# A change to a kernel

A Trainium2 kernel in raw Bass. Each change is traced through the code before it is run; then its result is given, and at the end why.

## The kernel

This version passes the check below. Parts that the changes do not touch are left out, as marked.

~~~python
import concourse.bass as bass
from concourse import mybir
from contextlib import ExitStack
def spectral_attention_mix(
    nc, x, adj, W1, b1, W2, b2, g_w, g_b, th_w, th_b, ph_w, ph_b,
    wo_w, wo_b, bn_gamma, bn_beta, bn_mean, bn_var, l1_bias, out,
):
    F32 = mybir.dt.float32
    ALU = mybir.AluOpType
    ACT = mybir.ActivationFunctionType
    AX = mybir.AxisListType
    B, N, D = x.shape
    H = W1.shape[1]
    C = g_w.shape[0]
    M = D // 2
    KC = D // 128
    MC = M // 128
    NA = N + 1
    EPS = 1e-5
    STEPS = N - 2
    HALF = N // 2
    F = 8
# ... lines 23 to 30 left out
    with ctx:
        def sb(name, shape):
            return ctx.enter_context(nc.sbuf_tensor(name, shape, F32))
        def sem(name):
            return ctx.enter_context(nc.semaphore(name))
        bank = [ctx.enter_context(nc.psum_tensor(f"bank{i}", [128, 512], F32)) for i in range(8)]
        ones = sb("ones", [128, 128])
        ident = sb("ident", [128, 128])
        ident15 = sb("ident15", [128, 128])
        after = sb("after", [128, 2 * N + 1])
        spike = sb("spike", [128, 2 * N + 1])
        below = sb("below", [128, N])
# ... lines 43 to 45 left out
        half = sb("half", [128, 2])
        adj_s = sb("adj_s", [N, N])
        w1_s = sb("w1_s", [128, KC, H])
        w2_s = sb("w2_s", [H, D])
        b2_s = sb("b2_s", [N, D])
        b1_s = sb("b1_s", [H, 1])
# ... lines 52 to 59 left out
        mixW = sb("mixW", [NA, N])
        U = sb("U", [N, N])
# ... lines 62 to 70 stand in the diff
        g_s = sb("g_s", [C, M])
        q_s = sb("q_s", [NA, M])
        Vg = sb("Vg", [128, 2, MC * N])
        p2 = sb("p2", [128, 2, KC, M])
        pT = sb("pT", [128, MC, D])
        mx = sb("mx", [128, 2, KC])
        nmx = sb("nmx", [128, 2, KC])
        rsum = sb("rsum", [128, 2, KC])
        rinv = sb("rinv", [128, 2, KC])
        xp = sb("xp", [N, 2, D])
        hp = sb("hp", [NA, 2, D])
        o2 = sb("o2", [N, 2, D])
        st1 = sb("st1", [N, 2, 6])
# ... lines 84 to 105 stand in the diff
        ne2r = sb("ne2r", [N, N])
        DD = sb("DD", [N, N, 2])
        Dl = sb("Dl", [N, HALF, 2, F])
        Qt = sb("Qt", [N, HALF, 2, F])
        rq = sb("rq", [N, 2, F])
        lam = sb("lam", [N, F])
        cnt = sb("cnt", [N, F])
        spread = sb("spread", [N, F, N])
# ... lines 114 to 123 left out
        S = sb("S", [N, N])
        QT = sb("QT", [N, N])
# ... lines 126 to 131 left out
        const = sem("const")
        v = sem("v")
# ... lines 134 to 146 stand in the diff
        hT_ready = sem("hT_ready")
        P_done = sem("P_done")
        P_ready = sem("P_ready")
        h1_done = sem("h1_done")
        h1_ready = sem("h1_ready")
# ... lines 152 to 170 left out
        st1_done = sem("st1_done")
        mv1_ready = sem("mv1_ready")
        nm1_ready = sem("nm1_ready")
        st2_done = sem("st2_done")
        mv2_ready = sem("mv2_ready")
        nm2_ready = sem("nm2_ready")
# ... lines 177 to 182 left out
        U4 = 4
# ... lines 184 to 186 left out
        class Batch:
            def __init__(self, j, n):
                self.j, self.n = j, n
            def exists(self):
                return self.j is not None or 0 <= self.n < B
            def plus(self, k):
                return Batch(self.j, self.n + k)
            def count(self, times=1, more=0):
                whole = times * (self.n + 1) + more
                return whole if self.j is None else self.j * (U4 * times) + whole
            def turn(self, slots, by=16):
                whole = by * (self.n // slots + 1)
# ... lines 199 to 208 stand in the diff
                for u in range(U4):
                    body(Batch(j, FIRST + u))
# ... lines 211 to 219 stand in the diff
            at = {"base": 0, "n": 0, "i": None, "per": 0}
            def here():
                if at["i"] is None:
                    return at["base"] + at["n"]
                return at["i"] * at["per"] + (at["base"] + at["n"])
            def step(ins):
                at["n"] += 1
                ins.then_inc(v, 1)
            def link(ins):
                step(ins)
                dve.wait_ge(v, here())
            def settle():
                dve.wait_ge(v, here())
            def looped(count, per, body):
                start = at["base"] + at["n"]
                with dve.Fori(0, count) as i:
                    at.update(base=start, n=0, i=i, per=per)
                    body(i)
                    assert at["n"] == per, (at["n"], per)
                at.update(base=start + count * per, n=0, i=None, per=0)
            def ttr(out_, a, b, acc, first=0.0):
                return dve.tensor_tensor_reduce(out=out_, in0=a, in1=b, scale=1.0, scalar=first,
                                                op0=ALU.mult, op1=ALU.add, accum_out=acc)
            def stt(out_, a, s_, b, op0, op1):
                return dve.scalar_tensor_tensor(out=out_, in0=a, scalar=s_, in1=b, op0=op0, op1=op1)
            def c1(k, w=1):
                return sc[:, k:k + w]
            I_N = ident[0:N, 0:N]
# ... lines 248 to 255 stand in the diff
            dve.tensor_scalar(c1(13), nodes[:, 4:5], EPS, None, ALU.add).then_inc(pow_in, 1)
            step(dve.tensor_reduce(c1(4), adj_s[:, :], AX.X, ALU.add))
            dve.wait_ge(pe, 3)
            step(dve.tensor_reduce(c1(5), AT, AX.X, ALU.add))
            step(ttr(junk[:, :], adj_s[:, :], I_N, c1(6)))
            dve.tensor_copy(gwT[:, :], bank[4][0:NA, 0:C])
            step(dve.tensor_copy(phT[:, :], bank[5][0:NA, 0:C]))
            link(dve.tensor_tensor(tb[:, :], adj_s[:, :], AT, op=ALU.add))
            link(dve.tensor_scalar(tb[:, :], tb[:, :], 0.5, None, ALU.mult))
# ... lines 265 to 271 stand in the diff
            link(dve.tensor_tensor(c1(15), nodes[:, 1:2], c1(14), op=ALU.mult))
            step(dve.tensor_scalar(wos[:, :], wo_s[:, :], c1(15), None, ALU.mult))
            link(dve.tensor_tensor(c1(16), nodes[:, 0:1], nodes[:, 3:4], op=ALU.subtract))
            step(stt(IB[:, N:NA], c1(16), c1(15), nodes[:, 2:3], ALU.mult, ALU.add))
# ... lines 276 to 323 stand in the diff
            link(dve.tensor_scalar(ne2[:, :], ne2[:, :], 1e-20, -1.0, ALU.max, ALU.mult))
            link(dve.tensor_copy(ne2r[:, 0:N - 1], ne2[:, 0:N - 1][:, ::-1]))
            STEP, LOW = c1(22), c1(23)
            def sturm_counts():
                step(dve.tensor_tensor(
                    Dl[:, :, :, :].rearrange("p i s f -> p (i s) f"),
                    DD[:, 0:HALF, :].rearrange("p i s -> p (i s)").unsqueeze(2).broadcast_to([N, N, F]),
                    lam[:, :].unsqueeze(1).broadcast_to([N, N, F]), op=ALU.subtract))
                settle()
                link(dve.tensor_copy(Qt[:, 0, :, :], Dl[:, 0, :, :]))
                for i in range(1, HALF):
                    link(dve.reciprocal(rq[:, :, :], Qt[:, i - 1, :, :]))
                    step(stt(Qt[:, i, 0, :], rq[:, 0, :], ne2[:, i - 1:i], Dl[:, i, 0, :], ALU.mult, ALU.add))
                    link(stt(Qt[:, i, 1, :], rq[:, 1, :], ne2[:, N - 1 - i:N - i], Dl[:, i, 1, :], ALU.mult, ALU.add))
                link(dve.reciprocal(rq[:, 0, :], Qt[:, HALF - 1, 0, :]))
                link(stt(Qt[:, HALF - 1, 1, :], rq[:, 0, :], ne2[:, HALF - 1:HALF], Qt[:, HALF - 1, 1, :], ALU.mult, ALU.add))
# ... lines 340 to 343 left out
            link(dve.tensor_tensor(spread[:, :, :], ident[0:N, 0:N].unsqueeze(1).broadcast_to([N, F, N]),
                                   cnt[:, :].unsqueeze(2).broadcast_to([N, F, N]), op=ALU.mult))
            mark['spread'] = here()
# ... lines 347 to 353 stand in the diff
            step(dve.tensor_scalar(LOW, c1(26), GRID, LO, ALU.mult, ALU.add))
            link(dve.memset(STEP, GRID / F))
            def refine(p):
                settle()
                link(dve.tensor_scalar(lam[:, :], fvec[0:N, :], STEP, LOW, ALU.mult, ALU.add))
                sturm_counts()
                link(dve.tensor_scalar(cnt[:, :], cnt[:, :], jcol[0:N, :], 0.0, ALU.is_le, ALU.add, accum_out=c1(24)))
                link(stt(LOW, c1(24), STEP, LOW, ALU.mult, ALU.add))
                step(dve.tensor_scalar(STEP, STEP, 1.0 / F, None, ALU.mult))
# ... lines 363 to 401 left out
            ttr(junk[:, :], z[:, :], z[:, :], c1(18)).then_inc(pow_in, 1)
            dve.wait_ge(powed, 3)
# ... lines 404 to 442 left out
            for k, q in ((2, 0), (6, 2)):
                link(dve.tensor_tensor(c1(33), quarters[:, q:q + 1], quarters[:, q + 1:q + 2], op=ALU.is_ge))
                choose(c1(34), c1(33), cut(10, k - 1), cut(10, k + 1))
                choose(cut(10, k), cut(6, k), cut(7, k), c1(34))
            link(dve.tensor_tensor(c1(33), k7[:, 9, 0:1], k7[:, 9, 1:2], op=ALU.is_ge))
            choose(c1(34), c1(33), cut(10, 2), cut(10, 6))
            choose(c1(35), cut(6, 4), cut(7, 4), c1(34))
            link(dve.tensor_scalar(z[:, :], z[:, :], c1(35), None, ALU.mult))
# ... lines 451 to 457 stand in the diff
            step(dve.tensor_copy(UT0[:, :], bank[3][0:N, 0:N]))
            mark['u0'] = here()
            dve.wait_ge(pe, 9)
            step(stt(NSw[:, :], bank[0][0:N, 0:N], -0.5, ident15[0:N, 0:N], ALU.mult, ALU.add))
            mark['ns'] = here()
            dve.wait_ge(pe, 10)
            step(dve.tensor_copy(U[:, :], bank[1][0:N, 0:N]))
            step(dve.tensor_tensor(UTI[0:N, :], I_N, bank[2][0:N, 0:N], op=ALU.add))
            mark['u'] = here()
# ... lines 467 to 472 left out
            def norm_stats(b, src, st, mv, st_done, mv_ready):
                dve.bn_stats(st[:, b.n % 2, :], src).then_inc(st_done, 1)
                dve.wait_ge(st_done, b.count())
                dve.memset(sc[:, 36:37], 0.0)
                dve.bn_aggr(mv[:, b.n % 2, :], st[:, b.n % 2, :]).then_inc(mv_ready, 1)
            def pool_pairs(b, src, dst, done, pooled, used):
                dve.wait_ge(done, b.count())
                wait(dve, used, b.count(more=-1))
                dve.tensor_reduce(dst[:, :], src[0:C, :].rearrange("p (m two) -> p m two", two=2),
                                  AX.X, ALU.max).then_inc(pooled, 1)
            def row_max(b, k):
# ... lines 484 to 486 left out
                                  AX.X, ALU.max).then_inc(mx_ready, 1)
                dve.wait_ge(mx_ready, b.count(2, k - 1))
# ... lines 489 to 495 stand in the diff
                    dve.reciprocal(rinv[:, s, :], rsum[:, s, :]).then_inc(inv_ready, 1)
                    dve.wait_ge(inv_ready, c.count())
                    for k in range(KC):
                        last = dve.tensor_scalar(p2[:, s, k, :], p2[:, s, k, :], rinv[:, s, k:k + 1], None, ALU.mult)
                    last.then_inc(p_ready2, 1)
                if b.exists():
                    pool_pairs(b, bank[0], phi, phi_done, phi_pooled, q_done)
                    pool_pairs(b, bank[1], g_s, g_done, g_pooled, vg_done)
                if d.exists():
                    s = d.n % 2
                    dve.wait_ge(mix_done, d.count())
# ... lines 507 to 516 stand in the diff
                    norm_stats(c, xp[:, c.n % 2, :], st2, mv2, st2_done, mv2_ready)
                if b.exists():
                    row_max(b, 0)
                if a.exists():
                    dve.wait_ge(x2_done, a.count())
                    dve.tensor_tensor(x2a[0:N, a.n % 4, :], bank[1][0:N, :], b2_s[:, :], op=ALU.add).then_inc(x2_ready, 1)
                if b.exists():
                    row_max(b, 1)
            steps(dve, vector_step)
        @block.sync
        def _(sp):
            def load(dst, src):
                sp.dma_start(dst, src).then_inc(loaded, 16)
# ... lines 530 to 535 left out
            for dst, w, bias in ((gwb, g_w, g_b), (phb, ph_w, ph_b), (thb, th_w, th_b)):
                load(dst[:, 0:N], w)
                load(dst[:, N:NA], column(bias))
            load(w1_s[:, :, :], W1.rearrange("(k p) h -> p k h", p=128))
            load(w2_s[:, :], W2)
            load(b1_s[:, :], column(b1))
            load(b2_s[:, :], b2.partition_broadcast(N))
            for i in range(2):
# ... lines 544 to 549 stand in the diff
                c, d = a.plus(-2), a.plus(-3)
                if d.exists():
                    sp.wait_ge(out_added, d.count())
                    sp.dma_start(d.of(out), o2[:, d.n % 2, :]).then_inc(out_saved[d.n % 2], 16)
                if c.exists() and a.plus(2).exists():
                    sp.wait_ge(xp_ready, c.count())
                    load_x(a.plus(2))
            steps(sp, transfer_step)
            for i in range(2):
                sp.wait_ge(out_saved[i], 16 * (B // 2))
        @block.gpsimd
        def _(pool):
            pool.memset(ones[:, :], 1.0).then_inc(const, 1)
            pool.memset(half[:, 0:1], 0.5).then_inc(const, 1)
            pool.memset(half[:, 1:2], -0.5).then_inc(const, 1)
            pool.memset(mixW[:, :], 1.0).then_inc(const, 1)
# ... lines 566 to 571 stand in the diff
            pool.memset(spike[:, :], 0.0).then_inc(const0, 1)
            pool.memset(below[:, :], 1.0).then_inc(const0, 1)
            pool.wait_ge(const0, 5)
            pool.affine_select(out=ident[:, :], in_=ident[:, :], compare_op=ALU.not_equal, fill=1.0,
                               base=0, pattern=[[-1, 128]], channel_multiplier=1).then_inc(const, 1)
            pool.affine_select(out=ident15[:, :], in_=ident15[:, :], compare_op=ALU.not_equal, fill=1.5,
                               base=0, pattern=[[-1, 128]], channel_multiplier=1).then_inc(const, 1)
            pool.affine_select(out=after[:, :], in_=after[:, :], compare_op=ALU.is_ge, fill=0.0,
                               base=-N - 1, pattern=[[1, 2 * N + 1]], channel_multiplier=0).then_inc(const, 1)
            pool.affine_select(out=spike[:, :], in_=spike[:, :], compare_op=ALU.not_equal, fill=1.0,
                               base=-N - 1, pattern=[[1, 2 * N + 1]], channel_multiplier=0).then_inc(const, 1)
            pool.affine_select(out=below[:, :], in_=below[:, :], compare_op=ALU.is_gt, fill=0.0,
                               base=0, pattern=[[-1, N]], channel_multiplier=1).then_inc(const, 1)
            for dst, first, pattern, mult in ((jcol, 0, [[0, 1]], 1), (grid, 1, [[1, F]], F), (fvec, 1, [[1, F]], 0)):
                pool.iota(dst[:, :], pattern=pattern, base=first, channel_multiplier=mult,
                          allow_small_or_imprecise_dtypes=True).then_inc(const, 1)
            def power(dst, src, e, n, counted):
                pool.wait_ge(pow_in, n)
                pool.tensor_tensor(out=dst, in0=src, in1=half[0:N, e:e + 1], op=ALU.pow).then_inc(counted, 1)
# ... lines 591 to 640 stand in the diff
                        wait(act, r_done, c.count(more=-1))
                        act.activation(pT[:, m, :], bank[4 + m][:, :], ACT.Copy).then_inc(pT_ready, 1)
                if b.exists():
                    act.wait_ge(q_done, b.count())
                    wait(act, f_done, b.count(2, -2))
# ... lines 646 to 661 stand in the diff
                        if k % 2 == 0:
                            act.wait_ge(nmax_ready, b.count(2, k // 2 - 1))
                        ins = act.activation(p2[:, s, k, :], bank[4 + k // 2][:, k % 2 * M:(k % 2 + 1) * M], ACT.Exp,
                                             bias=nmx[:, s, k:k + 1], accum_out=rsum[:, s, k:k + 1])
                        if k % 2:
                            ins.then_inc(exp_done, 1)
                if c.exists():
                    wait(act, mix_done, c.count(more=-2))
                    normalised(c, hp[0:N, c.n % 2, :], xp[:, c.n % 2, :], ln2, nm2_ready, hp_ready)
            steps(act, scalar_step)
        @block.tensor
        def _(te):
            def mm(dst, lhsT, rhs):
                return te.matmul(dst, lhsT, rhs, start=True, stop=True)
            te.wait_ge(const, CONSTS)
            te.wait_ge(loaded, 16 * LOADS)
            te.transpose(bank[0][0:N, 0:N], adj_s[:, :], ident[0:N, 0:N]).then_inc(pe, 1)
            te.transpose(bank[4][0:NA, 0:C], gwb[:, :], ident[:, :]).then_inc(pe, 1)
# ... lines 680 to 705 stand in the diff
            te.wait_ge(v, mark['u0'])
            mm(bank[0][0:N, 0:N], U0[:, :], U0[:, :]).then_inc(pe, 1)
            te.wait_ge(v, mark['ns'])
            mm(bank[1][0:N, 0:N], UT0[:, :], NSw[:, :])
            mm(bank[2][0:N, 0:N], NSw[:, :], UT0[:, :]).then_inc(pe, 1)
            te.wait_ge(v, mark['u'])
            mm(bank[3][0:NA, 0:N], IB[:, :], UTI[0:N, :])
            mm(bank[0][0:C, 0:N], wos[:, :], UTI[0:N, :]).then_inc(pe, 1)
# ... lines 714 to 725 stand in the diff
                    mm(bank[1][0:C, :], gwT[:, :], x2a[:, b.n % 4, :]).then_inc(g_done, 1)
                if d.exists():
                    te.wait_ge(hp_ready, d.count())
                    wait(te, out_added, d.count(more=-1))
                    mm(bank[7][0:N, :], mixW[:, :], hp[:, d.n % 2, :]).then_inc(mix_done, 1)
                if c.exists():
                    te.wait_ge(p_ready2, c.count())
                    for m in range(MC):
                        for k in range(KC):
                            last = te.transpose(bank[4 + m][:, k * 128:(k + 1) * 128],
                                                p2[:, c.n % 2, k, m * 128:(m + 1) * 128], ident[:, :])
                        last.then_inc(pT_done, 1)
                if b.exists():
                    te.wait_ge(phi_pooled, b.count())
                    mm(bank[6][0:NA, 0:M], thb[:, :], phi[:, :]).then_inc(q_done, 1)
                    te.wait_ge(g_pooled, b.count())
                    wait(te, xp_ready, c.count(more=-1))
# ... lines 743 to 753 stand in the diff
                    for m in range(MC):
                        te.wait_ge(pT_ready, c.count(2, m - 1))
                        last = te.matmul(bank[3][0:N, :], Vg[:, c.n % 2, m * N:(m + 1) * N], pT[:, m, :], start=False, stop=m == MC - 1)
# ... lines 757 to 763 stand in the diff
                    last.then_inc(f_done, 1)
                if b.exists():
                    te.wait_ge(q_ready, b.count())
                    scores(0)
                if a.exists():
                    te.wait_ge(h1_ready, a.count())
# ... lines 770 to 776 stand in the diff
_OUTS = [((128, 120, 512), 'float32')]
# ... lines 778 to 794 left out
~~~

## The check

Each version is built for the chip and then run in the instruction-level simulator with its race detector on. The run must end, and the outputs must be finite and agree with the reference within bounds. A version can fail by a data race, a semaphore race, a deadlock, NaN or inf, wrong values, a read of memory that it has not written, or a refusal by the build. The simulator fills memory that was never written with NaN and refuses most reads of bytes that still belong to an earlier tile.

## Change 1, to the kernel above

~~~diff
--- before.py
+++ after.py
@@ -62,9 +62,11 @@
         UTI = sb("UTI", [NA, N])
         VT = sb("VT", [C, N])
         x4 = sb("x4", [N, 4, D])
+        xl = sb("xl", [N, 2, D])
         h2 = sb("h2", [N, 2, D])
-        hT = sb("hT", [128, KC * N])
-        P_s = sb("P_s", [N, H])
+        hT = sb("hT", [128, 2, KC * N])
+        P_all = sb("P_all", [N, B * H])
+        P_s = sb("P_s", [N, 2, H])
         h1T = sb("h1T", [H, N])
         x2a = sb("x2a", [NA, 4, D])
         phi = sb("phi", [C, M])
@@ -84,22 +86,30 @@
         st2 = sb("st2", [N, 2, 6])
         mv1 = sb("mv1", [N, 2, 2])
         mv2 = sb("mv2", [N, 2, 2])
-        ln1 = sb("ln1", [N, 2, 4])
+        ln1 = sb("ln1", [N, 2, 5])
+        sums = sb("sums", [N, 2, 2])
+        perD = sb("perD", [128, 2])
         ln2 = sb("ln2", [N, 2, 4])
         eps = sb("eps", [128, 1])
         neg1 = sb("neg1", [128, 1])
         A = sb("A", [N, N])
-        Q = sb("Q", [N, N])
         onehot = sb("onehot", [N, 2, N])
         masks = sb("masks", [N, 2, 2, N])
-        ar = sb("ar", [N, N])
+        ar = sb("ar", [N, 2, N])
+        lap = sb("lap", [N, N])
+        rn = sb("rn", [N, N])
         ub = sb("ub", [N, N])
+        r1 = sb("r1", [N, N])
+        c10 = sb("c10", [N, 2])
+        junk4 = sb("junk4", [N, N])
+        junk2 = sb("junk2", [N, N])
+        junk3 = sb("junk3", [N, N])
         tb = sb("tb", [N, N])
         junk = sb("junk", [N, N])
         A1 = sb("A1", [N, N])
         sc = sb("sc", [N, 40])
         acol = sb("acol", [N, 1])
-        ucol = sb("ucol", [N, 1])
+        ucol = sb("ucol", [N, 2])
         Db = sb("Db", [N, N])
         Eb = sb("Eb", [N, N])
         ne2 = sb("ne2", [N, N])
@@ -134,13 +144,25 @@
         pe = sem("pe")
         powed = sem("powed")
         pow_in = sem("pow_in")
-        row_ready = sem("row_ready")
         hot_ready = sem("hot_ready")
         a_ready = sem("a_ready")
         norm2_ready = sem("norm2_ready")
         norm_ready = sem("norm_ready")
+        p_ready = sem("p_ready")
         u_ready = sem("u_ready")
-        p_ready = sem("p_ready")
+        qu_done = sem("qu_done")
+        Q_ready = sem("Q_ready")
+        row0_done = sem("row0_done")
+        t_done = sem("t_done")
+        sum_ready = sem("sum_ready")
+        mean_ready = sem("mean_ready")
+        ssq_ready = sem("ssq_ready")
+        r1_ready = sem("r1_ready")
+        r1_done = sem("r1_done")
+        masks_ready = sem("masks_ready")
+        acol_ready = sem("acol_ready")
+        P_kept = sem("P_kept")
+        xl_loaded = [sem(f"xl_loaded{i}") for i in range(2)]
         x_loaded = [sem(f"x_loaded{i}") for i in range(4)]
         h_ready = sem("h_ready")
         hT_done = sem("hT_done")
@@ -199,10 +221,12 @@
                 return whole if self.j is None else self.j * (U4 // slots * by) + whole
             def of(self, a):
                 return a[self.n] if self.j is None else a[bass.ds(self.j * U4 + self.n, 1)].rearrange("a n d -> (a n) d")
+        def arrived(t, s):
+            return (t - s) * 8 + 16
         def wait(eng, event, value):
             if not isinstance(value, int) or value > 0:
                 eng.wait_ge(event, value)
-        def steps(eng, body, first=-1):
+        def steps(eng, body, first=0):
             for s in range(first, FIRST):
                 body(Batch(None, s))
             with eng.Fori(0, TURNS) as j:
@@ -211,9 +235,9 @@
             for s in range(AFTER, LAST):
                 body(Batch(None, s))
         block = ctx.enter_context(nc.Block())
-        CONSTS = 15
+        CONSTS = 17
         LOADS = 19
-        HH = 19
+        HH = 21
         mark = {}
         @block.vector
         def _(dve):
@@ -248,8 +272,7 @@
             AT = bank[0][0:N, 0:N]
             dve.wait_ge(const, CONSTS)
             dve.wait_ge(loaded, 16 * LOADS)
-            dve.memset(Eb[:, N - 1:N], 0.0)
-            dve.tensor_copy(Q[:, :], I_N)
+            dve.tensor_copy(QT[:, :], I_N)
             dve.memset(ra[:, :], 0.0)
             dve.memset(rb[:, :], 0.0)
             step(dve.tensor_tensor(mixW[0:N, :], adj_s[:, :], adj_s[:, :], op=ALU.mult))
@@ -265,7 +288,7 @@
             link(dve.tensor_tensor(c1(7), c1(4), c1(5), op=ALU.add))
             dve.tensor_tensor(c1(8), c1(7), c1(6), op=ALU.subtract).then_inc(pow_in, 1)
             dve.wait_ge(pow_in, 2)
-            link(stt(ar[:, :], I_N, c1(8), tb[:, :], ALU.mult, ALU.subtract))
+            link(stt(lap[:, :], I_N, c1(8), tb[:, :], ALU.mult, ALU.subtract))
             dve.wait_ge(powed, 2)
             link(dve.tensor_scalar(junk[:, :], I_N, c1(9), None, ALU.mult))
             mark['diag'] = here()
@@ -276,48 +299,80 @@
             step(dve.tensor_copy(IB[:, 0:N], I_N))
             dve.wait_ge(pe, 4)
             settle()
-            stt(A[:, :], ar[:, :], c1(9), bank[1][0:N, 0:N], ALU.mult, ALU.mult).then_inc(a_ready, 1)
+            stt(A[:, :], lap[:, :], c1(9), bank[1][0:N, 0:N], ALU.mult, ALU.mult).then_inc(a_ready, 1)
             dve.wait_ge(a_ready, 1)
+            def take_row(k, s, src):
+                dve.wait_ge(masks_ready, k + 1)
+                link(dve.tensor_tensor(ar[:, s, :], src, masks[:, s, 0, :], op=ALU.mult))
+                ttr(junk[:, :], ar[:, s, :], ar[:, s, :], c1(s), 1e-30).then_inc(norm2_ready, 1)
+                ttr(junk2[:, :], ar[:, s, :], I_N, acol[:, :]).then_inc(acol_ready, 1)
+            def update_Q(k, s, first=False):
+                if not first:
+                    dve.wait_ge(Q_ready, k)
+                dve.wait_ge(qu_done, k + 1)
+                stt(QT[:, :], bank[1][0:N, 0:N], c10[:, s:s + 1], QT[:, :], ALU.mult, ALU.add).then_inc(Q_ready, 1)
+            def reflect(k, s, first):
+                Aa, a, u = bank[3][0:N, 0:N], ar[:, s, :], ub[:, :]
+                alpha = ar[:, s, bass.ds(k + 1, 1)]
+                settle()
+                step(dve.tensor_scalar(c1(2), alpha, 0.0, 2.0, ALU.is_ge, ALU.mult))
+                settle()
+                dve.wait_ge(p_ready, k + 1)
+                step(ttr(junk3[:, :], Aa, a, c1(6)))
+                step(dve.tensor_scalar(c1(22), Aa[:, bass.ds(k + 1, 1)], 2.0, None, ALU.mult))
+                dve.wait_ge(norm_ready, k + 1)
+                link(stt(c1(3), c1(2), -1.0, c1(5), ALU.add, ALU.mult))
+                dve.wait_ge(r1_ready, k + 1)
+                step(stt(c1(4), alpha, c1(3), c1(s), ALU.mult, ALU.add))
+                step(stt(c1(23), r1[:, bass.ds(k + 1, 1)], c1(3), c1(22), ALU.mult, ALU.add))
+                pair = here()
+                step(stt(u, masks[:, s, 1, :], c1(3), a, ALU.mult, ALU.add))
+                dve.wait_ge(v, pair)
+                step(dve.reciprocal(c1(7), c1(4)))
+                step(stt(c1(24), c1(23), c1(3), c1(6), ALU.mult, ALU.add))
+                pair = here()
+                step(stt(tb[:, :], r1[:, :], c1(3), Aa, ALU.mult, ALU.add))
+                stt(ucol[:, s:s + 1], onehot[:, 1 - s, 0:1], c1(3), acol[:, :], ALU.mult, ALU.add).then_inc(u_ready, 1)
+                dve.wait_ge(v, pair)
+                link(dve.tensor_scalar(c1(8), c1(24), c1(7), 0.5, ALU.mult, ALU.mult))
+                step(stt(tb[:, :], u, c1(8), tb[:, :], ALU.mult, ALU.subtract))
+                step(dve.tensor_scalar(c1(9), ub[:, bass.ds(k + 1, 1)], c1(7), None, ALU.mult))
+                settle()
+                step(stt(rn[:, :], tb[:, :], c1(9), r1[:, :], ALU.mult, ALU.add))
+                step(dve.tensor_scalar(c1(10), tb[:, bass.ds(k + 1, 1)], c1(7), None, ALU.mult))
+                settle()
+                step(stt(rn[:, :], u, c1(10), rn[:, :], ALU.mult, ALU.add))
+                step(ttr(junk4[:, :], tb[:, :], I_N, c1(11)))
+                settle()
+                take_row(k + 1, 1 - s, rn[:, :])
+                dve.wait_ge(u_ready, k + 1)
+                step(dve.tensor_scalar(c10[:, s:s + 1], ucol[:, s:s + 1], c1(7), -1.0, ALU.mult, ALU.mult))
+                step(dve.tensor_scalar(c1(12), c1(11), c1(7), None, ALU.mult))
+                settle()
+                link(stt(A1[:, :], tb[:, :], c10[:, s:s + 1], A[:, :], ALU.mult, ALU.subtract))
+                stt(A[:, :], u, c1(12), A1[:, :], ALU.mult, ALU.subtract).then_inc(a_ready, 1)
+                if not first:
+                    update_Q(k - 1, 1 - s, isinstance(k, int))
+            dve.wait_ge(row0_done, 1)
+            take_row(0, 0, bank[0][0:N, 0:N])
+            reflect(0, 0, True)
+            reflect(1, 1, False)
             start = at["base"] + at["n"]
-            with dve.Fori(0, STEPS, 2) as i:
-                at.update(base=start, n=0, i=i, per=HH)
+            with dve.Fori(2, STEPS - 1, 2) as i:
                 for s in range(2):
-                    at["base"], at["n"] = start + s * HH, 0
-                    R = bank[s][0:N, 0:N]
-                    k = i + s
-                    dve.wait_ge(row_ready, k + 1)
-                    link(dve.tensor_tensor(ar[:, :], R, masks[:, s, 0, :], op=ALU.mult))
-                    ttr(junk[:, :], ar[:, :], ar[:, :], c1(0), 1e-30).then_inc(norm2_ready, 1)
-                    step(dve.tensor_copy(Db[:, bass.ds(k, 1)], R[:, bass.ds(k, 1)]))
-                    step(dve.tensor_tensor(acol[:, :], bank[s][0:N, N:N + 1], below[0:N, bass.ds(k, 1)], op=ALU.mult))
-                    link(dve.tensor_scalar(c1(2), ar[:, bass.ds(k + 1, 1)], 0.0, 2.0, ALU.is_ge, ALU.mult))
-                    dve.wait_ge(norm_ready, k + 1)
-                    link(stt(c1(3), c1(2), -1.0, c1(1), ALU.add, ALU.mult))
-                    stt(ucol[:, :], ident[0:N, bass.ds(k + 1, 1)], c1(3), acol[:, :], ALU.mult, ALU.add).then_inc(u_ready, 1)
-                    step(stt(ub[:, :], masks[:, s, 1, :], c1(3), ar[:, :], ALU.mult, ALU.add))
-                    step(dve.tensor_scalar(Eb[:, bass.ds(k, 1)], c1(3), -1.0, None, ALU.mult))
-                    link(stt(c1(4), ar[:, bass.ds(k + 1, 1)], c1(3), c1(0), ALU.mult, ALU.add))
-                    link(dve.reciprocal(c1(5), c1(4)))
-                    dve.wait_ge(u_ready, k + 1)
-                    step(dve.tensor_scalar(c1(10), ucol[:, :], c1(5), None, ALU.mult))
-                    dve.wait_ge(p_ready, k + 1)
-                    P = bank[2][0:N, 0:N]
-                    link(ttr(junk[:, :], P, ub[:, :], c1(6)))
-                    link(dve.tensor_scalar(c1(7), c1(6), c1(5), 0.5, ALU.mult, ALU.mult))
-                    step(stt(c1(11), ucol[:, :], c1(7), bank[3][0:N, 0:1], ALU.mult, ALU.subtract))
-                    link(stt(tb[:, :], ub[:, :], c1(7), P, ALU.mult, ALU.subtract))
-                    step(dve.tensor_scalar(c1(12), c1(11), c1(5), None, ALU.mult))
-                    link(stt(A1[:, :], tb[:, :], c1(10), A[:, :], ALU.mult, ALU.add))
-                    stt(A[:, :], ub[:, :], c1(12), A1[:, :], ALU.mult, ALU.add).then_inc(a_ready, 1)
-                    link(ttr(junk[:, :], Q[:, :], ub[:, :], c1(20)))
-                    link(dve.tensor_scalar(c1(21), c1(20), c1(5), -1.0, ALU.mult, ALU.mult))
-                    step(stt(Q[:, :], ub[:, :], c1(21), Q[:, :], ALU.mult, ALU.add))
+                    at.update(base=start + (s - 2) * HH, n=0, i=i, per=HH)
+                    reflect(i + s, s, False)
                     assert at["n"] == HH, at["n"]
-            at.update(base=start + STEPS * HH, n=0, i=None, per=0)
-            dve.wait_ge(row_ready, N)
-            step(dve.tensor_copy(Db[:, N - 2:N - 1], bank[0][0:N, N - 2:N - 1]))
-            step(dve.tensor_copy(Db[:, N - 1:N], bank[1][0:N, N - 1:N]))
-            link(dve.tensor_copy(Eb[:, N - 2:N - 1], bank[0][0:N, N - 1:N]))
+            at.update(base=start + (STEPS - 2) * HH, n=0, i=None, per=0)
+            settle()
+            update_Q(STEPS - 1, 1)
+            dve.wait_ge(a_ready, STEPS + 1)
+            step(dve.tensor_tensor(tb[:, :], A[:, :], I_N, op=ALU.mult))
+            step(dve.tensor_tensor(rn[:, :], A[:, :], ident[0:N, 1:N + 1], op=ALU.mult))
+            mark['tridiagonal'] = here()
+            dve.wait_ge(t_done, 1)
+            step(dve.tensor_copy(Db[:, :], bank[6][0:N, 0:N]))
+            link(dve.tensor_copy(Eb[:, :], bank[7][0:N, 0:N]))
             step(dve.tensor_copy(DD[:, :, 0], Db[:, :]))
             step(dve.tensor_copy(DD[:, :, 1], Db[:, ::-1]))
             link(dve.tensor_tensor(ne2[:, :], Eb[:, :], Eb[:, :], op=ALU.mult))
@@ -347,7 +402,7 @@
             for s in range(2):
                 dve.wait_ge(pe, 5 + s)
                 step(dve.tensor_scalar(spread[:, s * F // 2:(s + 1) * F // 2, :],
-                                       bank[4 + s][0:N, 0:F * N // 2].rearrange("p (f n) -> p f n", f=F // 2),
+                                       bank[6 + s][0:N, 0:F * N // 2].rearrange("p (f n) -> p f n", f=F // 2),
                                        jcol[0:N, :], 0.0, ALU.is_le, ALU.add, accum_out=c1(24 + s)))
             settle()
             link(dve.tensor_tensor(c1(26), c1(24), c1(25), op=ALU.add))
@@ -451,7 +506,6 @@
             mark['z'] = here()
             dve.wait_ge(pe, 7)
             step(dve.tensor_copy(S[:, :], bank[0][0:N, 0:N]))
-            step(dve.tensor_copy(QT[:, :], bank[1][0:N, 0:N]))
             mark['s'] = here()
             dve.wait_ge(pe, 8)
             step(dve.tensor_copy(U0[:, :], bank[2][0:N, 0:N]))
@@ -489,7 +543,7 @@
                 dve.tensor_scalar(nmx[:, s, 2 * k:2 * k + 2], mx[:, s, 2 * k:2 * k + 2], -1.0, None,
                                   ALU.mult).then_inc(nmax_ready, 1)
             def vector_step(a):
-                b, c, d, n = a.plus(-1), a.plus(-2), a.plus(-3), a.plus(1)
+                b, c, d = a.plus(-1), a.plus(-2), a.plus(-3)
                 if c.exists():
                     s = c.n % 2
                     dve.wait_ge(exp_done, c.count(2))
@@ -507,10 +561,8 @@
                     if d.j is not None or d.n >= 2:
                         dve.wait_ge(out_saved[s], d.plus(-2).turn(2))
                     dve.tensor_tensor(o2[:, s, :], bank[7][0:N, :], xp[:, s, :], op=ALU.add).then_inc(out_added, 1)
-                if n.exists():
-                    dve.wait_ge(x_loaded[n.n % 4], n.turn(4))
-                    norm_stats(n, x4[:, n.n % 4, :], st1, mv1, st1_done, mv1_ready)
                 if c.exists():
+                    dve.wait_ge(x_loaded[c.n % 4], c.turn(4))
                     dve.wait_ge(r_done, c.count())
                     dve.tensor_tensor(xp[:, c.n % 2, :], bank[3][0:N, :], x4[:, c.n % 4, :], op=ALU.add).then_inc(xp_ready, 1)
                     dve.wait_ge(xp_ready, c.count())
@@ -544,6 +596,12 @@
                 load(hp[N:NA, i, :], l1_bias.rearrange("(a n) -> a n", a=1))
             def load_x(b):
                 sp.dma_start(x4[:, b.n % 4, :], b.of(x)).then_inc(x_loaded[b.n % 4], 16)
+            for t in range(2):
+                sp.dma_start(xl[:, t, :], x[t]).then_inc(xl_loaded[t], 16)
+            with sp.Fori(2, B - 1, 2) as i:
+                for s in range(2):
+                    sp.wait_ge(h_ready, i + s - 1)
+                    sp.dma_start(xl[:, s, :], x[bass.ds(i + s, 1)].rearrange("a n d -> (a n) d")).then_inc(xl_loaded[s], 16)
             for i in range(4):
                 load_x(Batch(None, i))
             def transfer_step(a):
@@ -566,6 +624,8 @@
             pool.memset(x2a[:, :, :], 1.0).then_inc(const, 1)
             pool.memset(eps[:, :], EPS).then_inc(const, 1)
             pool.memset(neg1[:, :], -1.0).then_inc(const, 1)
+            pool.memset(perD[:, 0:1], 1.0 / D).then_inc(const, 1)
+            pool.memset(perD[:, 1:2], -1.0 / D).then_inc(const, 1)
             pool.memset(ident[:, :], 0.0).then_inc(const0, 1)
             pool.memset(ident15[:, :], 0.0).then_inc(const0, 1)
             pool.memset(after[:, :], 1.0).then_inc(const0, 1)
@@ -591,50 +651,115 @@
             pool.wait_ge(const, CONSTS)
             power(sc[:, 14:15], sc[:, 13:14], 1, 1, powed)
             power(sc[:, 9:10], sc[:, 8:9], 1, 2, powed)
-            with pool.Fori(0, STEPS) as i:
-                pool.wait_ge(norm2_ready, i + 1)
-                pool.tensor_tensor(out=sc[:, 1:2], in0=sc[:, 0:1], in1=half[0:N, 0:1], op=ALU.pow).then_inc(norm_ready, 1)
-            power(sc[:, 19:20], sc[:, 18:19], 1, 3, powed)
-            def norm_factors(b, mv, ln, mv_ready, nm_ready):
-                s = b.n % 2
-                pool.wait_ge(mv_ready, b.count())
+            def factors(s, n, mv, ln, nm_ready, nth):
                 pool.tensor_tensor(out=ln[:, s, 3:4], in0=mv[:, s, 0:1], in1=neg1[0:N, :], op=ALU.mult)
                 pool.tensor_tensor(out=ln[:, s, 0:1], in0=mv[:, s, 1:2], in1=eps[0:N, :], op=ALU.add).then_inc(nm_ready, 1)
-                pool.wait_ge(nm_ready, b.count(3, -2))
+                pool.wait_ge(nm_ready, nth(1))
                 pool.tensor_tensor(out=ln[:, s, 1:2], in0=ln[:, s, 0:1], in1=half[0:N, 1:2], op=ALU.pow).then_inc(nm_ready, 1)
-                pool.wait_ge(nm_ready, b.count(3, -1))
+                pool.wait_ge(nm_ready, nth(2))
                 pool.tensor_tensor(out=ln[:, s, 2:3], in0=ln[:, s, 3:4], in1=ln[:, s, 1:2], op=ALU.mult).then_inc(nm_ready, 1)
+            def root_and_factors(t, s):
+                pool.wait_ge(norm2_ready, t + 1)
+                pool.tensor_tensor(out=sc[:, 5:6], in0=sc[:, s:s + 1], in1=half[0:N, 0:1], op=ALU.pow).then_inc(norm_ready, 1)
+                batch_factors(t, s)
+            def batch_factors(t, s):
+                pool.wait_ge(sum_ready, t + 1)
+                pool.tensor_tensor(out=ln1[:, s, 3:4], in0=sums[:, s, 0:1], in1=perD[0:N, 1:2], op=ALU.mult).then_inc(mean_ready, 1)
+                pool.wait_ge(ssq_ready, t + 1)
+                pool.tensor_tensor(out=ln1[:, s, 0:1], in0=sums[:, s, 1:2], in1=perD[0:N, 0:1], op=ALU.mult).then_inc(nm1_ready, 1)
+                pool.wait_ge(nm1_ready, t * 4 + 1)
+                pool.tensor_tensor(out=ln1[:, s, 4:5], in0=ln1[:, s, 0:1], in1=eps[0:N, :], op=ALU.add).then_inc(nm1_ready, 1)
+                pool.wait_ge(nm1_ready, t * 4 + 2)
+                pool.tensor_tensor(out=ln1[:, s, 1:2], in0=ln1[:, s, 4:5], in1=half[0:N, 1:2], op=ALU.pow).then_inc(nm1_ready, 1)
+                pool.wait_ge(nm1_ready, t * 4 + 3)
+                pool.tensor_tensor(out=ln1[:, s, 2:3], in0=ln1[:, s, 3:4], in1=ln1[:, s, 1:2], op=ALU.mult).then_inc(nm1_ready, 1)
+            for t in range(2):
+                root_and_factors(t, t)
+            with pool.Fori(2, STEPS - 1, 2) as i:
+                for s in range(2):
+                    root_and_factors(i + s, s)
+            with pool.Fori(STEPS, B - 1, 2) as i:
+                for s in range(2):
+                    batch_factors(i + s, s)
+            power(sc[:, 19:20], sc[:, 18:19], 1, 3, powed)
             def factors_step(a):
-                if a.plus(1).exists():
-                    norm_factors(a.plus(1), mv1, ln1, mv1_ready, nm1_ready)
-                if a.plus(-2).exists():
-                    norm_factors(a.plus(-2), mv2, ln2, mv2_ready, nm2_ready)
+                c = a.plus(-2)
+                if c.exists():
+                    pool.wait_ge(mv2_ready, c.count())
+                    factors(c.n % 2, c, mv2, ln2, nm2_ready, lambda k: c.count(3, k - 3))
             steps(pool, factors_step)
         @block.scalar
         def _(act):
             act.preload_act_table(ACT.Exp)
             act.wait_ge(const, CONSTS)
-            def selectors(k, s):
+            def select_row(k, s):
+                act.activation(onehot[:, s, :], ident[0:N, bass.ds(k, 1)].broadcast_to([N, N]), ACT.Copy).then_inc(hot_ready, 1)
+            def select_entries(k, s):
                 act.activation(masks[:, s, 0, :], after[0:N, bass.ds(N - k, N)], ACT.Copy)
-                act.activation(masks[:, s, 1, :], spike[0:N, bass.ds(N - k, N)], ACT.Copy)
-                act.activation(onehot[:, s, :], ident[0:N, bass.ds(k, 1)].broadcast_to([N, N]), ACT.Copy).then_inc(hot_ready, 1)
+                act.activation(masks[:, s, 1, :], spike[0:N, bass.ds(N - k, N)], ACT.Copy).then_inc(masks_ready, 1)
+            def next_row(k):
+                act.wait_ge(r1_done, k + 1)
+                act.activation(r1[:, :], bank[2][0:N, 0:N], ACT.Copy).then_inc(r1_ready, 1)
+            def sum_batch(t, s):
+                act.wait_ge(xl_loaded[s], arrived(t, s))
+                act.activation(h2[:, s, :], xl[:, s, :], ACT.Copy, accum_out=sums[:, s, 0:1]).then_inc(sum_ready, 1)
+            def sum_squares(t, s):
+                act.wait_ge(mean_ready, t + 1)
+                act.activation(h2[:, s, :], xl[:, s, :], ACT.Square, bias=ln1[:, s, 3:4],
+                               accum_out=sums[:, s, 1:2]).then_inc(ssq_ready, 1)
+            def keep_product(t, s):
+                act.wait_ge(P_done, t + 1)
+                act.activation(P_all[:, bass.ds(t * H, H)], bank[5][0:N, 0:H], ACT.Copy).then_inc(P_kept, 1)
+            def keep_transpose(t, s):
+                act.wait_ge(hT_done, t + 1)
+                act.activation(hT[:, s, :], bank[4][:, 0:KC * N], ACT.Copy).then_inc(hT_ready, 1)
+            def normalise(t, s):
+                act.wait_ge(nm1_ready, t * 4 + 4)
+                act.activation(h2[:, s, :], xl[:, s, :], ACT.Relu, bias=ln1[:, s, 2:3], scale=ln1[:, s, 1:2]).then_inc(h_ready, 1)
+            def beside_step(k, s, product, transpose):
+                next_row(k)
+                select_row(k + 2, s)
+                if transpose:
+                    keep_transpose(k - 1, 1 - s)
+                sum_batch(k, s)
+                if product:
+                    keep_product(k - 2, s)
+                sum_squares(k, s)
+                act.wait_ge(u_ready, k + 1)
+                select_entries(k + 2, s)
+                normalise(k, s)
             for k in range(2):
-                selectors(k, k)
-            with act.Fori(2, N, 2) as i:
+                select_row(k, k)
+                select_entries(k, k)
+            beside_step(0, 0, False, False)
+            beside_step(1, 1, False, True)
+            with act.Fori(2, STEPS - 1, 2) as i:
                 for s in range(2):
-                    act.wait_ge(a_ready, i + s)
-                    selectors(i + s, s)
+                    beside_step(i + s, s, True, True)
+            with act.Fori(STEPS, B - 1, 2) as i:
+                for s in range(2):
+                    keep_transpose(i + s - 1, 1 - s)
+                    sum_batch(i + s, s)
+                    keep_product(i + s - 2, s)
+                    sum_squares(i + s, s)
+                    normalise(i + s, s)
+            keep_transpose(B - 1, 1)
+            keep_product(B - 2, 0)
+            keep_product(B - 1, 1)
             act.wait_ge(loaded, 16 * LOADS)
             def normalised(b, dst, src, ln, nm_ready, ready):
                 s = b.n % 2
                 act.wait_ge(nm_ready, b.count(3))
                 act.activation(dst, src, ACT.Relu, bias=ln[:, s, 2:3], scale=ln[:, s, 1:2]).then_inc(ready, 1)
+            def take_product(a):
+                if a.exists():
+                    wait(act, h1_done, a.count(more=-2))
+                    at = a.n * H if a.j is None else a.j * (U4 * H) + a.n * H
+                    act.activation(P_s[:, a.n % 2, :], P_all[:, bass.ds(at, H)], ACT.Copy).then_inc(P_ready, 1)
+            act.wait_ge(P_kept, B)
+            take_product(Batch(None, 0))
             def scalar_step(a):
                 b, c, n = a.plus(-1), a.plus(-2), a.plus(1)
-                if a.exists():
-                    act.wait_ge(hT_done, a.count())
-                    wait(act, P_done, a.count(more=-1))
-                    act.activation(hT[:, :], bank[2][:, 0:KC * N], ACT.Copy).then_inc(hT_ready, 1)
                 if c.exists():
                     for m in range(MC):
                         act.wait_ge(pT_done, c.count(2, m - 1))
@@ -646,16 +771,11 @@
                     act.activation(q_s[:, :], bank[6][0:NA, 0:M], ACT.Copy).then_inc(q_ready, 1)
                     act.wait_ge(vg_done, b.count())
                     act.activation(Vg[:, b.n % 2, :], bank[3][:, 0:MC * N], ACT.Copy).then_inc(vg_ready, 1)
-                if a.exists():
-                    act.wait_ge(P_done, a.count())
-                    wait(act, h1_done, a.count(more=-1))
-                    act.activation(P_s[:, :], bank[2][0:N, 0:H], ACT.Copy).then_inc(P_ready, 1)
-                if n.exists():
-                    normalised(n, h2[:, n.n % 2, :], x4[:, n.n % 4, :], ln1, nm1_ready, h_ready)
+                take_product(n)
                 if a.exists():
                     act.wait_ge(h1_done, a.count())
                     wait(act, x2_done, a.count(more=-1))
-                    act.activation(h1T[:, :], bank[2][0:H, H:H + N], ACT.Relu, bias=b1_s[:, :]).then_inc(h1_ready, 1)
+                    act.activation(h1T[:, :], bank[2][0:H, 0:N], ACT.Relu, bias=b1_s[:, :]).then_inc(h1_ready, 1)
                 if b.exists():
                     s = b.n % 2
                     for k in range(KC):
@@ -680,26 +800,61 @@
             te.transpose(bank[5][0:NA, 0:C], phb[:, :], ident[:, :]).then_inc(pe, 1)
             te.wait_ge(v, mark['diag'])
             mm(bank[1][0:N, 0:N], ones[0:N, 0:N], junk[:, :]).then_inc(pe, 1)
-            with te.Fori(0, STEPS, 2) as i:
+            def reflect(k, s, last):
+                te.wait_ge(acol_ready, k + 1)
+                te.wait_ge(a_ready, k + 1)
+                mm(bank[3][0:N, 0:N], acol[:, 0:1].broadcast_to([N, N]), A[:, :]).then_inc(p_ready, 1)
+                te.wait_ge(hot_ready, k + 2)
+                mm(bank[2][0:N, 0:N], onehot[:, 1 - s, :], A[:, :]).then_inc(r1_done, 1)
+                if last:
+                    rotate(k - 1, 1 - s, isinstance(k, int))
+            def rotate(k, s, first=False):
+                te.wait_ge(u_ready, k + 1)
+                if not first:
+                    te.wait_ge(Q_ready, k)
+                mm(bank[1][0:N, 0:N], ucol[:, s:s + 1].broadcast_to([N, N]), QT[:, :]).then_inc(qu_done, 1)
+            def product(t, s):
+                te.wait_ge(hT_ready, t + 1)
+                if not (isinstance(t, int) and t == 0):
+                    te.wait_ge(P_kept, t)
+                for k in range(KC):
+                    last = te.matmul(bank[5][0:N, 0:H], hT[:, s, k * N:(k + 1) * N], w1_s[:, k, :], start=k == 0, stop=k == KC - 1)
+                last.then_inc(P_done, 1)
+            def transpose(t, s):
+                te.wait_ge(h_ready, t + 1)
+                if not (isinstance(t, int) and t == 0):
+                    te.wait_ge(hT_ready, t)
+                for k in range(KC):
+                    last = te.transpose(bank[4][:, k * N:(k + 1) * N], h2[:, s, k * 128:(k + 1) * 128], ident[0:N, 0:N])
+                last.then_inc(hT_done, 1)
+            te.wait_ge(hot_ready, 1)
+            te.wait_ge(a_ready, 1)
+            mm(bank[0][0:N, 0:N], onehot[:, 0, :], A[:, :]).then_inc(row0_done, 1)
+            reflect(0, 0, False)
+            reflect(1, 1, True)
+            transpose(0, 0)
+            with te.Fori(2, STEPS - 1, 2) as i:
                 for s in range(2):
-                    te.wait_ge(hot_ready, i + s + 1)
-                    te.wait_ge(a_ready, i + s + 1)
-                    mm(bank[s][0:N, 0:N], onehot[:, s, :], A[:, :])
-                    mm(bank[s][0:N, N:N + 1], A[:, :], onehot[:, s, 0:1]).then_inc(row_ready, 1)
-                    te.wait_ge(u_ready, i + s + 1)
-                    mm(bank[2][0:N, 0:N], ucol[:, 0:1].broadcast_to([N, N]), A[:, :])
-                    mm(bank[3][0:N, 0:1], A[:, :], ucol[:, 0:1]).then_inc(p_ready, 1)
-            te.wait_ge(hot_ready, N)
-            te.wait_ge(a_ready, STEPS + 1)
-            for s in range(2):
-                mm(bank[s][0:N, 0:N], onehot[:, s, :], A[:, :]).then_inc(row_ready, 1)
+                    reflect(i + s, s, True)
+                    transpose(i + s - 1, 1 - s)
+                    product(i + s - 2, s)
+            rotate(STEPS - 1, 1)
+            te.wait_ge(v, mark['tridiagonal'])
+            mm(bank[6][0:N, 0:N], ones[0:N, 0:N], tb[:, :])
+            mm(bank[7][0:N, 0:N], ones[0:N, 0:N], rn[:, :]).then_inc(t_done, 1)
+            with te.Fori(STEPS, B - 1, 2) as i:
+                for s in range(2):
+                    transpose(i + s - 1, 1 - s)
+                    product(i + s - 2, s)
+            transpose(B - 1, 1)
+            product(B - 2, 0)
+            product(B - 1, 1)
             te.wait_ge(v, mark['spread'])
             for s in range(2):
-                mm(bank[4 + s][0:N, 0:F * N // 2], ones[0:N, 0:N],
+                mm(bank[6 + s][0:N, 0:F * N // 2], ones[0:N, 0:N],
                    spread[:, s * F // 2:(s + 1) * F // 2, :]).then_inc(pe, 1)
             te.wait_ge(v, mark['z'])
-            te.transpose(bank[0][0:N, 0:N], z[:, :], ident[0:N, 0:N])
-            te.transpose(bank[1][0:N, 0:N], Q[:, :], ident[0:N, 0:N]).then_inc(pe, 1)
+            te.transpose(bank[0][0:N, 0:N], z[:, :], ident[0:N, 0:N]).then_inc(pe, 1)
             te.wait_ge(v, mark['s'])
             mm(bank[2][0:N, 0:N], QT[:, :], S[:, :])
             mm(bank[3][0:N, 0:N], S[:, :], QT[:, :]).then_inc(pe, 1)
@@ -714,12 +869,6 @@
             te.wait_ge(v, mark['weights'])
             def tensor_step(a):
                 b, c, d = a.plus(-1), a.plus(-2), a.plus(-3)
-                if a.exists():
-                    te.wait_ge(h_ready, a.count())
-                    wait(te, h1_ready, a.count(more=-1))
-                    for k in range(KC):
-                        last = te.transpose(bank[2][:, k * N:(k + 1) * N], h2[:, a.n % 2, k * 128:(k + 1) * 128], ident[0:N, 0:N])
-                    last.then_inc(hT_done, 1)
                 if b.exists():
                     te.wait_ge(x2_ready, b.count())
                     mm(bank[0][0:C, :], phT[:, :], x2a[:, b.n % 4, :]).then_inc(phi_done, 1)
@@ -743,11 +892,6 @@
                     for m in range(MC):
                         last = mm(bank[3][:, m * N:(m + 1) * N], g_s[:, m * 128:(m + 1) * 128], VT[:, :])
                     last.then_inc(vg_done, 1)
-                if a.exists():
-                    te.wait_ge(hT_ready, a.count())
-                    for k in range(KC):
-                        last = te.matmul(bank[2][0:N, 0:H], hT[:, k * N:(k + 1) * N], w1_s[:, k, :], start=k == 0, stop=k == KC - 1)
-                    last.then_inc(P_done, 1)
                 if c.exists():
                     te.wait_ge(vg_ready, (b if b.exists() else c).count())
                     te.matmul(bank[3][0:N, :], UTI[:, :], x2a[:, c.n % 4, :], start=True, stop=False)
@@ -757,7 +901,7 @@
                     last.then_inc(r_done, 1)
                 if a.exists():
                     te.wait_ge(P_ready, a.count())
-                    mm(bank[2][0:H, H:H + N], P_s[:, :], U[:, :]).then_inc(h1_done, 1)
+                    mm(bank[2][0:H, 0:N], P_s[:, a.n % 2, :], U[:, :]).then_inc(h1_done, 1)
                 def scores(k):
                     for l in range(2 * k, 2 * k + 2):
                         last = mm(bank[4 + k][:, l % 2 * M:(l % 2 + 1) * M], x2a[:, b.n % 4, l * 128:(l + 1) * 128], q_s[:, :])
@@ -770,7 +914,7 @@
                     mm(bank[1][0:N, :], h1T[:, :], w2_s[:, :]).then_inc(x2_done, 1)
                 if b.exists():
                     scores(1)
-            steps(te, tensor_step, 0)
+            steps(te, tensor_step)
 _INS = ['x', 'adj', 'L0_gnn_W1', 'L0_gnn_b1', 'L0_gnn_W2', 'L0_gnn_b2', 'L0_gnn_g_w', 'L0_gnn_g_b', 'L0_gnn_th_w',
         'L0_gnn_th_b', 'L0_gnn_ph_w', 'L0_gnn_ph_b', 'L0_gnn_wo_w', 'L0_gnn_wo_b', 'L0_gnn_bn_gamma',
         'L0_gnn_bn_beta', 'L0_gnn_bn_mean', 'L0_gnn_bn_var', 'L1_gnn_bias']
~~~

### Trace

1. Hunks in order.
 - Buffers: `xl`, two-slot `hT`/`P_s`/`ar`/`ucol`, `P_all [N, B*H]`, `sums`, `perD`, `lap`, `rn`, `r1`, `c10`, junk tiles; `Q` goes.
 - Semaphores: `row_ready` goes; about fifteen added.
 - `steps` starts at 0; `CONSTS` 17, `HH` 21.
 - Vector: `take_row`, `update_Q`, `reflect`, with the diagonals taken from `A` through banks 6/7; spread moves to banks 6/7; the `QT` copy goes; layer-1 `norm_stats` goes.
 - Sync: `xl` loads. Pool: `batch_factors`. Scalar: `beside_step`, `take_product`.
 - Tensor: new `reflect`, `rotate`, `transpose`, `product`; `hT`/`P` blocks leave `tensor_step`.

2. Sizes: the output is (128, 120, 512), so B=128, N=120, STEPS=118, KC=4. `Fori(2, STEPS - 1, 2)` gives i=2..116, so k=2..117. `Fori(STEPS, B - 1, 2)` gives 118..126, so t=118..127. `KC*N`=480 and `F*N//2`=480 both fit 512 fp32 of a bank. H is not printed, so the SBUF total cannot be formed.

3. Constants: two `perD` memsets raise `const` by 2, matching 15→17. `HH`: c2, junk3, c22, c3 (4); c4, c23, u (7); reciprocal, c24, tb (10); c8, tb, c9 (13); rn, c10, rn, junk4 (17); `take_row` link (18); `c10[:, s]`, c12, A1 (21). With `base=start + (s - 2) * HH` and i=2, s=0, `here()` begins at start. It agrees.

4. Algebra. `Aa` broadcasts a·A and `r1` is row k+1. c24 = aAa + 2·c3·Aa[k+1] + c3²·A[k+1,k+1], which is uAu. tb = u·c8 − p. `A1 = tb*c10 - A` with c10 = −u/h, then `A = u*c12 - A1`, gives A + tb·u/h + u·tb/h. `rn` is that update for row k+1. `update_Q` forms (I − uuᵀ/h)QT, hence Qᵀ directly, so the dropped transpose is replaced.

5. Diagonals: `A * I_N` summed by ones gives A[j,j]. `ident[0:N, 1:N + 1]` picks A[j+1,j], and column 119 is zero, replacing the removed `Eb` memset. `dve.wait_ge(a_ready, STEPS + 1)` covers the final `A`.

6. Does the vector engine read its own results too early? The Trainium skill warns that the drain does not make a same-engine read-after-write safe. c4 and c23 are waited through the first `pair`; u, c7 and c24 through the second; the link on c8 also covers tb. ar is linked. `c1(s)` arrives via `norm_ready`, `acol` via `p_ready` (PE waited `acol_ready`), `A` via `p_ready` (PE waited `a_ready`), and QT via `Q_ready`. The initial QT copy is far behind many settled instructions.

7. Can `r1`, bank 2 or bank 3 be overwritten while read? `next_row(k)` waits `r1_done` k+1; its matmul follows PE's `acol_ready` k+1, issued by DVE after the `rn` reads of step k−1. Bank 2's previous reader signalled `r1_ready`, which DVE waited before that. Bank 3's readers also precede it. `A` is rewritten only after DVE met `p_ready` and `r1_ready` k+1, so both matmuls had read it.

8. `onehot[:, s]`: `select_row(k + 2, s)` follows `r1_done` k+1, and `u_ready` k was met in `beside_step(k-1)`; for k=0 only PE's row-0 matmul used slot 0, earlier in PE program order, in which matmuls complete. `masks[:, s]`: `select_entries(k + 2, s)` waits `u_ready` k+1, raised after both mask reads. DVE's onehot read is covered through `r1_ready`, since PE waited `hot_ready` k+2. The last `take_row(118)` needs `masks_ready` 119; ACT produces 120.

9. `ucol[:, s]` and bank 1: `rotate(k)` waits `u_ready` k+1 and `Q_ready` k. Slot s is rewritten at k+2, after `update_Q(k)` met `qu_done` k+1 in step k+1. `rotate(0)` omits `Q_ready`, correct as zero updates precede. `rotate(117)` and the last `update_Q(117, 1)` match.

10. Deadlock? At middle k: PE `reflect(k)` needs `hot_ready` k+2 from `beside_step(k-1)`; ACT there needs `u_ready` k and pool results of batch k−1. Pool's `root(k)` follows `batch_factors(k-1)`, which needs only ACT's two sums. ACT `keep_transpose(k-1)` needs PE's transpose, which needs `h_ready` k, already raised, and `hT_ready` k−1. `keep_product(k-2)` needs `product(k-2)`, needing `hT_ready` k−1 and `P_kept` k−2, both from the earlier step. No cycle. At the tail, `product(127)` waits `P_kept` 127, given by `keep_product(126)`, and ACT issues 126 before 127.

11. Layer-1 buffers. `sum_batch(t)` overwrites `h2[s]` after `keep_transpose(t-1)` met `hT_done` t, so transpose t−2 is done. `hT[s]` at t is rewritten after `P_done` t−1, so product t−2 is done. Bank 4 is guarded by `hT_ready`, bank 5 by `P_kept`. `xl[s]`: the load for t waits `h_ready` t−1, so normalise t−2 is done; `arrived(2,0)`=32, two loads. `sums` and `ln1` reuse is ordered by `mean_ready`, `nm1_ready` and `sum_ready`. Pool's read of `ln1[:, s, 3:4]` is covered through `ssq_ready`, which ACT raised after `mean_ready`. nm1 rises 4 per t, with waits 4t+1..4t+4.

12. Removed tensor block: it carried `wait(te, h1_ready, a.count(more=-1))` protecting bank 2. Does the new h1 matmul race ACT's h1T read? In the previous step PE executes `te.wait_ge(h1_ready, a.count())` before the x2 matmul, so the read is done. `P_s` two slots: `take_product(n)` waits `h1_done` n−1, meaning batch n−2. `act.wait_ge(P_kept, B)` covers `P_all`.

13. Moved read: the vector step gains `dve.wait_ge(x_loaded[c.n % 4], c.turn(4))` before using `x4`; `load_x(c+4)` waits `xp_ready` c+1. Starting steps at 0 removes only batch 0's layer-1 work, now done earlier, and `take_product(Batch(None, 0))` supplies `P_s`.

14. Banks 6/7 and later: DVE reads Db/Eb before `mark['spread']`, so spread's rewrite is ordered. Bank 5's `scores(1)` follows PE's `P_ready`, behind ACT's last `keep_product`. Operands: each DVE instruction has one PSUM tensor; pool touches SBUF only; the DMA touches SBUF and DRAM.

15. The riskiest access is `r1`, single-buffered across three engines; `te.wait_ge(acol_ready, k + 1)` closes it. No fault emerged; unprinted H and SBUF space remain the main doubt. A pass is forecast.

Verdict before the run: it passes the check (chance of passing: 85 in 100).

### Result

The version passed the check.

## Why change 1 passed

A near version failed with a data race:

~~~text
PsumBankConflict: PSUM bank conflict (core 0): Activation READ(bank5) and the earlier PE WRITE(bank5) both use PSUM bank 5, partitions 0-31, and nothing orders them: the earlier instruction is PE instruction #1385 and engine Activation is only synchronized with PE instructions through #1381.
Prior Instruction I-3592 :  PE Matmult out=[dt.float32@bank5_set:[[512, 120], [1, 128]]] in=[dt.float32@w1_s_set+384:[[512, 128], [1, 128]], dt.float32@hT_set+840:[[960, 128], [1, 120]]] start_tensor_calc=False stop_tensor_calc=True tile_size=(128, 128) tile_position=(0, 0)  update:S[P_done]++1
[cut]
~~~

From that version to this one:

~~~diff
--- before.py
+++ after.py
@@ -816,4 +816,6 @@
             def product(t, s):
                 te.wait_ge(hT_ready, t + 1)
+                if not (isinstance(t, int) and t == 0):
+                    te.wait_ge(P_kept, t)
                 for k in range(KC):
                     last = te.matmul(bank[5][0:N, 0:H], hT[:, s, k * N:(k + 1) * N], w1_s[:, k, :], start=k == 0, stop=k == KC - 1)
@@ -821,4 +823,6 @@
             def transpose(t, s):
                 te.wait_ge(h_ready, t + 1)
+                if not (isinstance(t, int) and t == 0):
+                    te.wait_ge(hT_ready, t)
                 for k in range(KC):
                     last = te.transpose(bank[4][:, k * N:(k + 1) * N], h2[:, s, k * 128:(k + 1) * 128], ident[0:N, 0:N])
~~~

The riskiest place is the end of the `product` sequence, where bank 5 has one buffer and two products run back to back. After the loop PE runs `transpose(B - 1, 1)`, `product(B - 2, 0)`, `product(B - 1, 1)`. ACT runs `keep_transpose(B - 1, 1)`, then the two `keep_product` calls. `hT_ready` 128 comes from that transpose copy, before `keep_product(126)` has read bank 5, so it cannot hold `product(127)` back. `te.wait_ge(P_kept, t)` does: it waits for 127, raised when that read completes.

The near version lacks the line. Its message fits this tail: the write is #1385, `hT_set+840` is slot 1, chunk 3 (480 + 360), and ACT is ordered only through #1381, four matmuls earlier. So the reader is likely `keep_product(126)`, ordered by `P_done` after `product(126)` only; the message does not name the ACT instruction.

Inside the loops `product(t)` follows `transpose(t+1)`, whose `h_ready` t+2 comes from `normalise(t+1)`, issued on ACT's strict FIFO after `keep_product(t-1)`. That orders bank 5 there without the new line.

The rule is from the message and the Trainium skill's PSUM page: two engines on one bank and quadrant need an ordering.

On a chip. No chip run of this version is shown, and a pass in the simulator leaves that open.

The trace in hindsight. The forecast was right. Step 11 decided it with "bank 5 by `P_kept`", and step 10 traced the tail: `product(127)` waits for 127, given by `keep_product(126)`, which ACT issues first. Step 15 named `r1` as the riskiest access, while the near run broke at bank 5. Step 2 left the space total open because H was not printed; the pass settles that the build accepts it, and the message's `w1_s_set+384` for chunk 3 implies H = 128.

To carry over. When a single PSUM bank passes from a producer to a copying engine, trace the drain code after the loop as well: an order that the loop body supplies through another semaphore can be missing where two producers run back to back.
